# A change to a kernel

A Trainium2 kernel in raw Bass. Each change is traced through the code before it is run; then its result is given, and at the end why.

## The inputs

From the reference program:

~~~python
kernel_name = 'mk_seq_postln_d1_jaxref_r8_ae1b4d'
_drawn_inputs = setup_inputs
def setup_inputs(seed: int=0):
    np.random.seed(seed)
    _w = jnp.asarray
    def _L0_attn_setup():
        import jax, jax.numpy as jnp
        import numpy as np
        D_MODEL = 256
        H = 16
        D_K = D_MODEL // H
        key = jax.random.key(seed)
        ks = jax.random.split(key, 9)
        b, n, d = (2, 256, D_MODEL)
        s = 1.0 / np.sqrt(d)
        return {'x': jax.random.normal(ks[0], (b, n, d), jnp.float32), 'Wq': jax.random.normal(ks[1], (d, d), jnp.float32) * s, 'bq': jax.random.normal(ks[2], (d,), jnp.float32) * 0.01, 'Wk': jax.random.normal(ks[3], (d, d), jnp.float32) * s, 'bk': jax.random.normal(ks[4], (d,), jnp.float32) * 0.01, 'Wv': jax.random.normal(ks[5], (d, d), jnp.float32) * s, 'bv': jax.random.normal(ks[6], (d,), jnp.float32) * 0.01, 'Wo': jax.random.normal(ks[7], (d, d), jnp.float32) * s, 'bo': jax.random.normal(ks[8], (d,), jnp.float32) * 0.01}
    _L0_attn_in = _L0_attn_setup()
    def _L0_ffn_setup():
        import jax, jax.numpy as jnp
        import numpy as np
        B, S, H = (1, 128, 256)
        F = 128
        E = 16
        K = 2
        NS = 1
        ROUTE_SCALE = 1.0
        key = jax.random.key(seed)
        ks = jax.random.split(key, 8)
        def w(k, shape, fan_in):
            return jax.random.normal(k, shape, jnp.float32) * fan_in ** (-0.5)
        return {'hidden_states': jax.random.normal(ks[0], (B, S, H), jnp.float32), 'gate_w': w(ks[1], (H, E), H), 'expert_bias': jnp.zeros((E,), jnp.float32), 'shared_gate_w': w(ks[2], (H, F * NS), H), 'shared_up_w': w(ks[3], (H, F * NS), H), 'shared_down_w': w(ks[4], (F * NS, H), F * NS), 'experts_gate_up': w(ks[5], (E, H, 2 * F), H), 'experts_down': w(ks[6], (E, F, H), F)}
    _L0_ffn_in = _L0_ffn_setup()
    _d = {'L0_attn_x': _L0_attn_in['x'], 'L0_attn_Wq': _L0_attn_in['Wq'], 'L0_attn_bq': _L0_attn_in['bq'], 'L0_attn_Wk': _L0_attn_in['Wk'], 'L0_attn_bk': _L0_attn_in['bk'], 'L0_attn_Wv': _L0_attn_in['Wv'], 'L0_attn_bv': _L0_attn_in['bv'], 'L0_attn_Wo': _L0_attn_in['Wo'], 'L0_attn_bo': _L0_attn_in['bo'], 'L0_ffn_gate_w': _L0_ffn_in['gate_w'], 'L0_ffn_expert_bias': _L0_ffn_in['expert_bias'], 'L0_ffn_shared_gate_w': _L0_ffn_in['shared_gate_w'], 'L0_ffn_shared_up_w': _L0_ffn_in['shared_up_w'], 'L0_ffn_shared_down_w': _L0_ffn_in['shared_down_w'], 'L0_ffn_experts_gate_up': _L0_ffn_in['experts_gate_up'], 'L0_ffn_experts_down': _L0_ffn_in['experts_down']}
    _x0 = _d['L0_attn_x']
    _d['L0_attn_x'] = jax.random.normal(jax.random.fold_in(jax.random.key(seed), 1), (4, 1024, 256), dtype=_x0.dtype)
    del _x0
    return _d
def setup_inputs(seed=0):
    import zlib
    import numpy as np
    out = dict(_drawn_inputs(seed))
    spreads = {'L0_ffn_expert_bias': (0.0, 0.1)}
    factors = {'L0_attn_bq': 8.0, 'L0_attn_bk': 8.0}
    for name, (base, spread) in spreads.items():
        noise = np.random.default_rng([zlib.crc32(name.encode()), seed]).standard_normal(out[name].shape)
        drawn = base * np.exp(spread * noise) if base else spread * noise
        out[name] = jnp.asarray(drawn.astype(out[name].dtype))
    for name, factor in factors.items():
        out[name] = (out[name] * factor).astype(out[name].dtype)
    return out
~~~

## The kernel

This version passes the check below. Parts that the changes do not touch are left out, as marked.

~~~python
from contextlib import ExitStack
import numpy as np
import concourse.bass as bass
from concourse import mybir
F32 = mybir.dt.float32
BF16 = mybir.dt.bfloat16
I32 = mybir.dt.int32
U32 = mybir.dt.uint32
ALU = mybir.AluOpType
ACT = mybir.ActivationFunctionType
AX = mybir.AxisListType
P = 128
B, N, D = 4, 1024, 256
H, DK = 16, 16
DC = D // P
GH = 4
GROUPS = H // GH
GW = GH * DK
STEPS = B * GROUPS
CH = 512
HALVES = N // CH
CT = CH // P
NT = N // P
TILES = B * NT
E, F, TOPK = 16, 128, 2
EPS = 1e-5
NEG = -1e30
PRODUCTS = [(0, 0), (0, 1), (1, 0), (0, 2), (2, 0), (1, 1)]
KS = len(PRODUCTS) * DK
KM = KS + 3
UNITS = [(qc, kt) for qc in range(HALVES) for kt in range(CT * (qc + 1))]
NU = len(UNITS)
DIAG = [u for u, (qc, kt) in enumerate(UNITS) if kt >= CT * qc]
# ... lines 34 to 40 stand in the diff
def wait_count(eng, sem, value):
    if isinstance(value, int) and value <= 0:
        return
    eng.wait_ge(sem, value)
# ... lines 45 to 47 left out
def build(nc, x, xT, Wq, bq, Wk, bk, Wv, bv, Wo, bo, gate_w, expert_bias, sg_w, su_w, sd_w, gu_w, down_w, out):
    with ExitStack() as ctx:
        def sb(name, shape, dt):
            return ctx.enter_context(nc.sbuf_tensor(name, shape, dt))
        def sem(name):
            return ctx.enter_context(nc.semaphore(name))
        def dram(name, shape, dt):
            return nc.dram_tensor(name, shape, dt, kind="Internal").ap()
        qk_parts = dram("qk_parts", (2, 3, B * D, N), BF16)
        y_sorted = dram("y_sorted", (ROWS, D), F32)
        z_sorted = dram("z_sorted", (ROWS, D), F32)
        ps = ctx.enter_context(nc.psum_tensor("ps", [P, 8, CH], F32))
# ... lines 60 to 70 left out
        wgu = sb("wgu", [P, E, DC, 2 * F], F32)
        wdn = sb("wdn", [P, E, D], F32)
        ident = sb("ident", [P, P], F32)
        ident_b = sb("ident_b", [P, P], BF16)
        mask_b = sb("mask_b", [P, P], BF16)
# ... lines 76 to 79 left out
        v_all = sb("v_all", [P, STEPS, NT, GW], F32)
        y_all = v_all[:, :, :, :].rearrange("p a b c -> p (a b c)").rearrange("p (t d) -> p t d", d=D)
        a_all = sb("a_all", [P, STEPS, NT, GW], F32)
        sh_all = a_all[:, :, :, :].rearrange("p a b c -> p (a b c)").rearrange("p (t d) -> p t d", d=D)
        stacks = sb("stacks", [P, 2, 2, GH, N], BF16)
        yT_all = stacks[:, :, :, :, :].rearrange("p a b c d -> p (a b c d)").bitcast(F32) \
            .rearrange("p (c t) -> p c t", c=DC)
        work = sb("work", [P, 8192], F32)
        def piece(at, *dims):
            n = int(np.prod(dims))
            v = work[:, at:at + n]
            if len(dims) == 2:
                v = v.rearrange("p (a b) -> p a b", b=dims[1])
            if len(dims) == 3:
                v = v.rearrange("p (a b c) -> p a b c", b=dims[1], c=dims[2])
            return v
# ... lines 96 to 100 left out
        with ExitStack() as c1:
# ... lines 102 to 113 left out
            big_loaded = sem("big_loaded")
# ... lines 115 to 117 left out
            def _(sp):
                def load(b, half):
                    sp.dma_start(xt[half], xT_v[:, :, bass.ds(b * N + half * CH, CH)]).then_inc(xt_loaded[half], 16)
                def store(b, half):
                    for t in range(4):
                        sp.wait_ge(lo_ready, (2 * b + half) * 4 + t + 1)
                        sp.dma_start(
                            qk_parts[t // 2, :, bass.ds(b * D + (t % 2) * P, P), half * CH:(half + 1) * CH]
                            .rearrange("r p t -> p r t"), parts[t]).then_inc(stored[t], 16)
                load(0, 0)
                with sp.Fori(0, B - 1) as b:
                    sp.wait_ge(v_ready[1], 2 * b)
                    load(b, 1)
                    store(b, 0)
                    sp.wait_ge(v_ready[1], 2 * b + 1)
                    load(b + 1, 0)
                    store(b, 1)
                sp.wait_ge(v_ready[1], 2 * (B - 1))
                load(B - 1, 1)
                store(B - 1, 0)
                store(B - 1, 1)
                for t in range(4):
                    sp.wait_ge(stored[t], 16 * 2 * B)
            @blk.gpsimd
            def _(pool):
                pool.memset(ident[:, :], 0.0).then_inc(const_zeroed, 1)
                pool.memset(ident_b[:, :], 0.0).then_inc(const_zeroed, 1)
                pool.memset(mask_b[:, :], 0.0).then_inc(const_zeroed, 1)
# ... lines 146 to 151 left out
                pool.affine_select(out=ident_b[:, :], in_=ident_b[:, :], compare_op=ALU.not_equal, fill=1.0, base=0,
                                   pattern=[[-1, P]], channel_multiplier=1).then_inc(const_ready, 1)
                pool.affine_select(out=mask_b[:, :], in_=mask_b[:, :], compare_op=ALU.is_ge, fill=NEG, base=0,
# ... lines 155 to 159 left out
                with pool.Fori(0, B) as b:
                    for half in range(2):
                        for t in range(4):
                            pool.wait_ge(mid_ready, (2 * b + half) * 4 + t + 1)
                            pool.tensor_tensor(parts[t][:, 2, :], rest[t], parts[t][:, 1, :],
                                               ALU.subtract).then_inc(lo_ready, 1)
            @blk.scalar
            def _(act):
# ... lines 168 to 173 left out
                act.dma_start(bo_all[:, :], bo.partition_broadcast(P)).then_inc(big_loaded, 16)
                act.dma_start(ebias[:, :], expert_bias.partition_broadcast(P)).then_inc(big_loaded, 16)
                act.dma_start(wo[:, :, :], Wo.rearrange("(c p) n -> p c n", p=P)).then_inc(big_loaded, 16)
                act.dma_start(gate[:, :, :], gate_w.rearrange("(c p) n -> p c n", p=P)).then_inc(big_loaded, 16)
# ... lines 178 to 185 stand in the diff
                    act.wait_ge(proj_ready[t], 2 * b + half + 1)
                    act.wait_ge(stored[t], 16 * (2 * b + half))
                    act.activation(parts[t][:, 0, :], ps[:, t, :], ACT.Identity,
                                   bias=bqk[:, t // 2, t % 2:t % 2 + 1]).then_inc(hi_ready, 1)
                def middle(b, half, t):
                    act.wait_ge(rest_ready[t], 2 * b + half + 1)
                    act.activation(parts[t][:, 1, :], rest[t], ACT.Copy).then_inc(mid_ready, 1)
                with act.Fori(0, B) as b:
                    for half in range(2):
                        high(b, half, 0)
                        for t in range(1, 4):
# ... lines 197 to 203 stand in the diff
                with dve.Fori(0, B) as b:
                    for half in range(2):
                        for t in range(4):
                            dve.wait_ge(hi_ready, (2 * b + half) * 4 + t + 1)
                            dve.scalar_tensor_tensor(rest[t], ps[:, t, :], bqk[:, t // 2, t % 2:t % 2 + 1],
                                                     parts[t][:, 0, :], ALU.add,
                                                     ALU.subtract).then_inc(rest_ready[t], 1)
                        for i in range(2):
                            dve.wait_ge(v_ready[i], 2 * b + half + 1)
                            for j in range(2):
                                tile = half * CT + 2 * i + j
# ... lines 215 to 220 left out
            def _(pe):
                pe.wait_ge(w_loaded, 16 * 6)
                with pe.Fori(0, B) as b:
                    for half in range(2):
                        pe.wait_ge(xt_loaded[half], 16 * b + 16)
                        for t in range(4):
                            pe.wait_ge(rest_ready[t], 2 * b + half)
                            for c in range(DC):
                                mm = pe.matmul(ps[:, t, :], wqk[:, t // 2, c, (t % 2) * P:(t % 2 + 1) * P],
                                               xt[half][:, c, :], start=(c == 0), stop=(c == DC - 1))
                            mm.then_inc(proj_ready[t], 1)
                        for i in range(2):
                            pe.wait_ge(v_copied[i], 2 * b + half)
                            for j in range(2):
                                tt = 2 * i + j
                                for c in range(DC):
                                    mm = pe.matmul(ps[:, 4 + i, j * D:(j + 1) * D],
                                                   xt[half][:, c, tt * P:(tt + 1) * P], wv[:, c, :],
                                                   start=(c == 0), stop=(c == DC - 1))
                            mm.then_inc(v_ready[i], 1)
# ... lines 241 to 270 stand in the diff
            pv_done = sem("pv_done")
            o_copied = sem("o_copied")
            oT_ready = sem("oT_ready")
            recip_ready = sem("recip_ready")
            a_written = sem("a_written")
            vg_ready = sem("vg_ready")
            blk = c2.enter_context(nc.Block())
            @blk.sync
            def _(sp):
                def load_stacks(i, r):
                    for n, (qp, kp) in enumerate(PRODUCTS):
                        for s, (dst, part) in enumerate(((qs, qp), (ks, kp))):
# ... lines 283 to 293 stand in the diff
                for n in range(ROWS * D // (P * 4096)):
# ... lines 295 to 314 stand in the diff
                        .then_inc(vg_ready, 1)
                def mask(i, u):
                    off = P * (UNITS[u][1] - CT * UNITS[u][0])
                    s = (u % PSLOTS) * GH
                    wait_apart(pool, exp_done, 2 * (NU * i + u) + 2, pool_waited)
                    blk_ = probs[:, s:s + GH, off:off + P]
                    pool.affine_select(out=blk_, in_=blk_, compare_op=ALU.is_ge, fill=0.0, base=0,
                                       pattern=[[0, GH], [1, P]], channel_multiplier=-1).then_inc(masked, 1)
                def step(i, r, more=True):
# ... lines 324 to 344 stand in the diff
                        act.wait_ge(score_ready, 2 * (NU * i + u) + pair + 1)
                        act.activation(probs[:, s + 2 * pair:s + 2 * pair + 2, off:CH],
                                       ps[:, SCORE_BANK + 2 * pair:SCORE_BANK + 2 * pair + 2, off:CH],
                                       ACT.Exp, scale=float(DK) ** -0.5).then_inc(exp_done, 1)
                def copy_out(i, qc):
# ... lines 350 to 403 stand in the diff
                    wait_count(dve, a_written, 2 * i + qc)
                    dve.reciprocal(recip[:, :, :], o[:, :, :, DK]).then_inc(recip_ready, 1)
                    dve.wait_ge(recip_ready, 2 * i + qc + 1)
                    dve.tensor_tensor(a_all[:, bass.ds(i, 1), qc * CT:(qc + 1) * CT, :]
                                      .rearrange("p a t (h e) -> p (a t) h e", e=DK), o[:, :, :, 0:DK],
# ... lines 409 to 448 stand in the diff
                    else:
                        pe.wait_ge(exp_done, 2 * (NU * i + u) + 2)
                    if kt == 0:
                        wait_count(pe, o_copied, 2 * i + qc)
                    for h in range(GH):
# ... lines 454 to 517 stand in the diff
        weight = sb("weight", [P, TOPK, TILES], F32)
        row_of = sb("row_of", [P, TOPK, TILES], U32)
        block_expert = sb("block_expert", [P, SLOT_BLOCKS], U32)
        with ExitStack() as c3:
            attn = [piece(1024 * r, CT, D) for r in range(2)]
            attnT = [piece(2048 + 1024 * r, DC, CH) for r in range(2)]
            xr = [piece(4096 + 1024 * r, CT, D) for r in range(2)]
            res = [piece(6144 + 1024 * r, CT, D) for r in range(2)]
            yT = [c3.enter_context(nc.sbuf_tensor(f"yT{r}", [P, DC, CH], F32)) for r in range(2)]
            stats = c3.enter_context(nc.sbuf_tensor("stats", [P, CT, 6], F32))
            moments = c3.enter_context(nc.sbuf_tensor("moments", [P, CT, 2], F32))
            rstd = c3.enter_context(nc.sbuf_tensor("rstd", [P, CT], F32))
            enl = c3.enter_context(nc.sbuf_tensor("enl", [P, CT, E], F32))
# ... lines 531 to 536 stand in the diff
            aT_ready = sem("aT_ready")
            aT_copied = sem("aT_copied")
            wo_ready = sem("wo_ready")
# ... lines 540 to 554 left out
            blk = c3.enter_context(nc.Block())
            def two_stages(eng, front, back):
                front(0, 0, 0)
                with eng.Fori(0, B - 1) as b:
# ... lines 559 to 561 left out
                    back(2 * b + 1, b, 1)
                front(2 * B - 1, B - 1, 1)
                back(2 * B - 2, B - 1, 0)
# ... lines 565 to 574 stand in the diff
                    pool.wait_ge(aT_ready, 2 * b)
                    pool.tensor_copy(attn[r].rearrange("p t (g e) -> p t g e", g=GROUPS),
                                     a_all[:, bass.ds(b * GROUPS, GROUPS), r * CT:(r + 1) * CT, :]
# ... lines 578 to 585 left out
                def back(c, b, r):
# ... lines 587 to 589 left out
                    pool.tensor_copy(yT_all[:, :, bass.ds(c * CH, CH)], yT[r][:, :, :]).then_inc(yT_saved, 1)
                two_stages(pool, front, back)
            @blk.scalar
            def _(act):
                def front(c, b, r):
                    act.wait_ge(aT_ready, c + 1)
                    wait_count(act, wo_ready, 2 * c - 2)
                    act.activation(attnT[r], ps[:, 0:2, :], ACT.Copy).then_inc(aT_copied, 1)
                def back(c, b, r):
                    act.wait_ge(yT_ready, c + 1)
                    act.wait_ge(yT_saved, c)
                    act.activation(yT[r][:, :, :], ps[:, 4:6, :], ACT.Copy).then_inc(yT_copied, 1)
# ... lines 602 to 607 left out
            def _(dve):
# ... lines 609 to 629 left out
                def route(c, b, r):
                    tiles = bass.ds(c * CT, CT)
# ... lines 632 to 650 left out
            def _(pe):
                def project(c, b, r):
                    pe.wait_ge(attn_ready, c + 1)
                    pe.wait_ge(aT_copied, c)
                    for h in range(DC):
                        for t in range(CT):
                            mm = pe.transpose(ps[:, h, t * P:(t + 1) * P], attn[r][:, t, h * P:(h + 1) * P],
# ... lines 658 to 661 left out
                    for i in range(2):
                        for t in (2 * i, 2 * i + 1):
                            for h in range(DC):
                                mm = pe.matmul(ps[:, 2 + i, (t % 2) * D:(t % 2 + 1) * D],
# ... lines 666 to 668 left out
                def back(c, b, r):
                    pe.wait_ge(y_ready, c + 1)
                    pe.wait_ge(yT_copied, c)
                    for h in range(DC):
                        for t in range(CT):
                            mm = pe.transpose(ps[:, 4 + h, t * P:(t + 1) * P], res[r][:, t, h * P:(h + 1) * P],
# ... lines 675 to 678 left out
                    for t in range(CT):
                        for h in range(DC):
                            mm = pe.matmul(ps[:, 6, t * E:(t + 1) * E], yT[r][:, h, t * P:(t + 1) * P], gate[:, h, :],
# ... lines 682 to 684 left out
        with ExitStack() as c4:
# ... lines 686 to 714 left out
            def _(pool):
# ... lines 716 to 725 left out
            def _(act):
# ... lines 727 to 732 left out
            def _(dve):
# ... lines 734 to 787 left out
                with dve.Fori(0, B) as b:
                    for r in range(2):
# ... lines 790 to 794 left out
                        for i in range(2):
                            dve.wait_ge(down_ready, 2 * c + i + 1)
                            tiles = bass.ds(c * CT + 2 * i, 2)
# ... lines 798 to 801 left out
            def _(pe):
# ... lines 803 to 806 left out
                with pe.Fori(0, B) as b:
                    for r in range(2):
                        c = 2 * b + r
                        pe.wait_ge(hid_ready, 2 * b)
                        for w, bank, s in ((wsg, 2 + 2 * r, gate_ready), (wsu, 3 + 2 * r, up_ready)):
                            for h in range(DC):
                                mm = pe.matmul(ps[:, bank, :], w[:, h, :], yT_all[:, h, bass.ds(c * CH, CH)],
# ... lines 814 to 816 left out
                        for i in range(2):
                            pe.wait_ge(shared_done, 2 * c)
                            for t in (2 * i, 2 * i + 1):
                                mm = pe.matmul(ps[:, 6 + i, (t % 2) * D:(t % 2 + 1) * D],
                                               hid[r][:, t * P:(t + 1) * P], wsd[:, :], start=True, stop=True)
                            mm.then_inc(down_ready, 1)
        with ExitStack() as c5:
# ... lines 824 to 860 left out
            def _(sp):
# ... lines 862 to 1016 left out
def kernel(**inputs):
# ... lines 1018 to 1031 left out
    for name in _INS:
        a = _np.ascontiguousarray(given[name])
        arrays[f"in_{name}"] = a
        args.append(nc.dram_tensor(f"in_{name}", a.shape, _mybir.dt.from_np(a.dtype), kind="ExternalInput").ap())
    args.append(nc.dram_tensor("out_0", (B, N, D), _mybir.dt.float32, kind="ExternalOutput").ap())
# ... lines 1037 to 1039 left out
~~~

## The check

Each version is built for the chip and then run in the instruction-level simulator with its race detector on. The run must end, and the outputs must be finite and agree with the reference within bounds. A version can fail by a data race, a semaphore race, a deadlock, NaN or inf, wrong values, a read of memory that it has not written, or a refusal by the build. The simulator fills memory that was never written with NaN and refuses most reads of bytes that still belong to an earlier tile.

## Change 1, to the kernel above

~~~diff
--- before.py
+++ after.py
@@ -34,7 +34,31 @@
 PSLOTS = 3
 MAXES = [(qt, h, half) for qt in range(NT) for h in range(GH) for half in range(qt // CT + 1)]
 NM = len(MAXES)
-MAX_AT = {u: (6 * (u - 1), min(6 * u, NM)) for u in range(1, 9)}
+NM0 = CT * GH
+STACKS = 3
+def unit_width(u):
+    qc, kt = UNITS[u]
+    return CH - max(0, P * (kt - CT * qc))
+def piece_width(n):
+    qt, _, half = MAXES[n]
+    return min(CH, (qt + 1) * P - half * CH)
+def attention_order():
+    main = [("scores", 0, 0), ("scores", 0, 1), ("weigh", -1, 0)]
+    for u in range(NU - 1):
+        main += [("scores", u + 1, 0), ("scores", u + 1, 1), ("weigh", u, 0)]
+    cost = [unit_width(u) * (2 if what == "weigh" else 1) for what, u, _ in main]
+    pieces = [piece_width(n) + 60 for n in range(NM)]
+    order, n, done, spent = [], 0, 0, 0
+    for item, c in zip(main, cost):
+        order.append(item)
+        done += c
+        while n < NM and (spent + pieces[n] / 2) / sum(pieces) <= done / sum(cost):
+            order.append(("max", n, 0))
+            spent += pieces[n]
+            n += 1
+    assert n == NM
+    return order
+ORDER = attention_order()
 SLOT_BLOCKS = TILES * TOPK + E
 PAIRS = SLOT_BLOCKS // 2
 ROWS = SLOT_BLOCKS * P
@@ -178,8 +202,6 @@
                 act.dma_start(wsg[:, :, :], sg_w.rearrange("(c p) n -> p c n", p=P)).then_inc(big_loaded, 16)
                 act.dma_start(wsu[:, :, :], su_w.rearrange("(c p) n -> p c n", p=P)).then_inc(big_loaded, 16)
                 act.dma_start(wsd[:, :], sd_w).then_inc(big_loaded, 16)
-                act.dma_start(wgu[:, :, :, :].rearrange("p e c n -> p (e c) n"),
-                              gu_w.rearrange("e (c p) n -> p (e c) n", p=P)).then_inc(big_loaded, 16)
                 act.dma_start(wdn[:, :, :], down_w.rearrange("e p n -> p e n")).then_inc(big_loaded, 16)
                 act.wait_ge(w_loaded, 16 * 6)
                 def high(b, half, t):
@@ -197,7 +219,7 @@
                             high(b, half, t)
                             middle(b, half, t - 1)
                         middle(b, half, 3)
-                act.wait_ge(big_loaded, 16 * 9)
+                act.wait_ge(big_loaded, 16 * 8)
             @blk.vector
             def _(dve):
                 dve.wait_ge(w_loaded, 16 * 6)
@@ -241,30 +263,33 @@
         with ExitStack() as c2:
             probs = piece(0, PSLOTS * GH, CH)
             vg = [c2.enter_context(nc.sbuf_tensor(f"vg{r}", [P, NT, GH, 32], F32)) for r in range(2)]
+            vg.append(work[:, 6144:7168].rearrange("p (t h e) -> p t h e", t=NT, h=GH))
             oT = [c2.enter_context(nc.sbuf_tensor(f"oT{r}", [P, CH], F32)) for r in range(2)]
-            mT = [c2.enter_context(nc.sbuf_tensor(f"mT{r}", [3 * GH, N], BF16)) for r in range(2)]
+            mT = [c2.enter_context(nc.sbuf_tensor(f"mT{r}", [3 * GH, CH], BF16)) for r in range(2)]
             recip = c2.enter_context(nc.sbuf_tensor("recip", [P, CT, GH], F32))
-            m_lo_half = c2.enter_context(nc.sbuf_tensor("m_lo_half", [P, NT, GH], F32))
-            m_hi_half = c2.enter_context(nc.sbuf_tensor("m_hi_half", [P, CT, GH], F32))
             m_neg = c2.enter_context(nc.sbuf_tensor("m_neg", [P, NT, GH], F32))
-            m_rest = c2.enter_context(nc.sbuf_tensor("m_rest", [P, 2, NT, GH], F32))
+            m_neg_late = c2.enter_context(nc.sbuf_tensor("m_neg_late", [P, CT, GH], F32))
+            m_rest = c2.enter_context(nc.sbuf_tensor("m_rest", [P, NT, GH], F32))
             m_parts = c2.enter_context(nc.sbuf_tensor("m_parts", [P, NT, 3, GH], BF16))
-            zero = piece(PSLOTS * GH * CH, 1024)
-            qs = [stacks[:, r, 0] for r in range(2)]
-            ks = [stacks[:, r, 1] for r in range(2)]
+            zero = piece(7168, 1024)
+            third = wgu[:, :, :, :].rearrange("p e c n -> p (e c n)")[:, 0:2 * GH * N // 2].bitcast(BF16) \
+                .rearrange("p (s h t) -> p s h t", s=2, h=GH)
+            qs = [stacks[:, 0, 0], stacks[:, 1, 0], third[:, 0]]
+            ks = [stacks[:, 0, 1], stacks[:, 1, 1], third[:, 1]]
+            TURN_MAX0 = 6
             SCORE_BANK, MAX_BANK, OUT_BANK, MISC_BANK = 0, 4, 6, 7
             misc_b = ps[:, MISC_BANK, :].bitcast(BF16)
             ones_ready = sem("ones_ready")
             zero_ready = sem("zero_ready")
             zero_stored = sem("zero_stored")
-            stack_loaded = [sem(f"stack_loaded{r}") for r in range(2)]
+            stack_loaded = [sem(f"stack_loaded{r}") for r in range(STACKS)]
             m_loaded = [sem(f"m_loaded{r}") for r in range(2)]
             score_max_ready = sem("score_max_ready")
             reduced = sem("reduced")
             m_step = sem("m_step")
-            m_ready = sem("m_ready")
-            mT_ready = sem("mT_ready")
-            mT_copied = sem("mT_copied")
+            m_ready = [sem(f"m_ready{r}") for r in range(2)]
+            mT_ready = [sem(f"mT_ready{r}") for r in range(2)]
+            mT_copied = [sem(f"mT_copied{r}") for r in range(2)]
             score_ready = sem("score_ready")
             exp_done = sem("exp_done")
             masked = sem("masked")
@@ -283,11 +308,18 @@
                             sp.dma_start(dst[r][n * DK:(n + 1) * DK],
                                          qk_parts[s, part, bass.ds(i * GW, GW), :]
                                          .rearrange("(h d) t -> d h t", d=DK)).then_inc(stack_loaded[r], 16)
-                def load_max(i, r):
-                    sp.wait_ge(mT_copied, i + 1)
+                def load_max(i, r, qc):
+                    sp.wait_ge(mT_copied[qc], i + 1)
                     for part in range(3):
-                        sp.dma_start(qs[r][KS + part:KS + part + 1], mT[r][part * GH:(part + 1) * GH, :])\
-                            .then_inc(m_loaded[r], 16)
+                        sp.dma_start(qs[r][KS + part:KS + part + 1, :, qc * CH:(qc + 1) * CH],
+                                     mT[qc][part * GH:(part + 1) * GH, :]).then_inc(m_loaded[qc], 16)
+                def step(i, r, more=True, load=True):
+                    load_max(i, r, 1)
+                    if more:
+                        if load:
+                            wait_count(sp, pv_done, NU * i)
+                            load_stacks(i + 2, (r + 2) % STACKS)
+                        load_max(i + 1, (r + 1) % STACKS, 0)
                 load_stacks(0, 0)
                 load_stacks(1, 1)
                 sp.wait_ge(zero_ready, 1)
@@ -295,20 +327,21 @@
                     sp.dma_start(y_sorted[n * 16 * P:(n + 1) * 16 * P, :].rearrange("(p a) d -> p (a d)", p=P)
                                  .rearrange("p (a d) -> p a d", a=4),
                                  zero.unsqueeze(1).broadcast_to((P, 4, 1024))).then_inc(zero_stored, 16)
-                load_max(0, 0)
-                with sp.Fori(0, (STEPS - 2) // 2) as j:
-                    for r in range(2):
-                        load_max(2 * j + r + 1, 1 - r)
-                        sp.wait_ge(pv_done, NU * (2 * j + r + 1))
-                        load_stacks(2 * j + r + 2, r)
-                load_max(STEPS - 1, 1)
+                load_max(0, 0, 0)
+                step(0, 0)
+                with sp.Fori(0, 4) as j:
+                    for q in range(STACKS):
+                        step(STACKS * j + q + 1, (q + 1) % STACKS)
+                step(13, 13 % STACKS)
+                step(14, 14 % STACKS, load=False)
+                step(15, 15 % STACKS, more=False)
                 sp.wait_ge(zero_stored, 16 * (ROWS * D // (P * 4096)))
             @blk.gpsimd
             def _(pool):
-                for r in range(2):
+                for r in range(STACKS):
                     pool.memset(vg[r][:, :, :, DK:32], 1.0).then_inc(ones_ready, 1)
                 pool.memset(zero, 0.0).then_inc(zero_ready, 1)
-                pool.wait_ge(ones_ready, 4)
+                pool.wait_ge(ones_ready, 2 * STACKS)
                 def values(i, r):
                     pool.tensor_copy(vg[r][:, :, :, 0:DK],
                                      v_all[:, bass.ds(i, 1)].rearrange("p a t (h e) -> p (a t) h e", e=DK))\
@@ -324,21 +357,22 @@
                     for u in DIAG[:CT]:
                         mask(i, u)
                     if more:
-                        wait_count(pool, pv_done, NU * i)
-                        values(i + 1, 1 - r)
+                        wait_count(pool, pv_done, NU * (i - 1))
+                        values(i + 1, (r + 1) % STACKS)
                     for u in DIAG[CT:]:
                         mask(i, u)
                 values(0, 0)
                 step(0, 0)
-                with pool.Fori(0, (STEPS - 2) // 2) as j:
-                    step(2 * j + 1, 1)
-                    step(2 * j + 2, 0)
-                step(STEPS - 1, 1, more=False)
+                with pool.Fori(0, 4) as j:
+                    for q in range(STACKS):
+                        step(STACKS * j + q + 1, (q + 1) % STACKS)
+                step(13, 13 % STACKS)
+                step(14, 14 % STACKS)
+                step(15, 15 % STACKS, more=False)
             @blk.scalar
             def _(act):
                 def exp(i, u):
-                    qc, kt = UNITS[u]
-                    off = max(0, P * (kt - CT * qc))
+                    off = CH - unit_width(u)
                     s = (u % PSLOTS) * GH
                     wait_count(act, pv_done, NU * i + u - PSLOTS + 1)
                     for pair in range(2):
@@ -350,54 +384,57 @@
                     act.wait_ge(pv_done, NU * i + (CT if qc == 0 else NU))
                     wait_count(act, oT_ready, 2 * i + qc - 1)
                     act.activation(oT[qc][:, :], ps[:, OUT_BANK, :], ACT.Copy).then_inc(o_copied, 1)
-                def copy_max(i, k2, r):
-                    act.wait_ge(mT_ready, i + 1)
-                    wait_count(act, m_loaded[r], 48 * k2)
-                    act.activation(mT[r][:, :], misc_b[0:3 * GH, :], ACT.Copy).then_inc(mT_copied, 1)
-                def step(i, k2, r, prev=True, more=True):
+                def copy_max(i, qc):
+                    act.wait_ge(mT_ready[qc], i + 1)
+                    wait_count(act, m_loaded[qc], 48 * i)
+                    act.activation(mT[qc][:, :], misc_b[0:3 * GH, 0:CH], ACT.Copy).then_inc(mT_copied[qc], 1)
+                def step(i, prev=True, more=True):
                     for u in range(NU):
                         exp(i, u)
-                        if u == 0 and prev:
-                            copy_out(i - 1, 1)
+                        if u == 0:
+                            if prev:
+                                copy_out(i - 1, 1)
+                            copy_max(i, 1)
                         if u == CT:
                             copy_out(i, 0)
-                        if u == NU - 2 and more:
-                            copy_max(i + 1, k2 + r, 1 - r)
-                copy_max(0, 0, 0)
-                step(0, 0, 0, prev=False)
-                with act.Fori(0, (STEPS - 2) // 2) as j:
-                    step(2 * j + 1, j, 1)
-                    step(2 * j + 2, j + 1, 0)
-                step(STEPS - 1, STEPS // 2 - 1, 1, more=False)
+                        if u == TURN_MAX0 + 1 and more:
+                            copy_max(i + 1, 0)
+                copy_max(0, 0)
+                step(0, prev=False)
+                with act.Fori(0, 4) as j:
+                    for q in range(STACKS):
+                        step(STACKS * j + q + 1)
+                step(13)
+                step(14)
+                step(15, more=False)
                 copy_out(STEPS - 1, 1)
             @blk.vector
             def _(dve):
-                def maxima(i, lo, hi):
-                    for n in range(lo, hi):
-                        qt, h, half = MAXES[n]
-                        w = min(CH, (qt + 1) * P - half * CH)
-                        dst = m_lo_half[:, qt, h:h + 1] if half == 0 else m_hi_half[:, qt - CT, h:h + 1]
-                        dve.wait_ge(score_max_ready, NM * i + n + 1)
-                        dve.tensor_reduce(dst, ps[:, MAX_BANK + n % 2, 0:w], AX.X, ALU.max).then_inc(reduced, 1)
-                def max_parts(i):
-                    dve.wait_ge(reduced, NM * (i + 1))
-                    dve.tensor_tensor(m_lo_half[:, CT:NT, :], m_lo_half[:, CT:NT, :], m_hi_half[:, :, :],
-                                      ALU.max).then_inc(m_step, 1)
-                    dve.wait_ge(m_step, 6 * i + 1)
-                    dve.tensor_scalar(m_neg[:, :, :], m_lo_half[:, :, :], -1.0, None, ALU.mult).then_inc(m_step, 1)
-                    dve.wait_ge(m_step, 6 * i + 2)
-                    wait_count(dve, mT_ready, i)
-                    dve.tensor_copy(m_parts[:, :, 0, :], m_neg[:, :, :]).then_inc(m_step, 1)
-                    dve.wait_ge(m_step, 6 * i + 3)
-                    dve.tensor_tensor(m_rest[:, 0], m_neg[:, :, :], m_parts[:, :, 0, :], ALU.subtract)\
-                        .then_inc(m_step, 1)
-                    dve.wait_ge(m_step, 6 * i + 4)
-                    dve.tensor_copy(m_parts[:, :, 1, :], m_rest[:, 0]).then_inc(m_step, 1)
-                    dve.wait_ge(m_step, 6 * i + 5)
-                    dve.tensor_tensor(m_rest[:, 1], m_rest[:, 0], m_parts[:, :, 1, :], ALU.subtract)\
-                        .then_inc(m_step, 1)
-                    dve.wait_ge(m_step, 6 * i + 6)
-                    dve.tensor_copy(m_parts[:, :, 2, :], m_rest[:, 1]).then_inc(m_ready, 1)
+                def maximum(i, n):
+                    qt, h, half = MAXES[n]
+                    dst = m_neg[:, qt, h:h + 1] if half == 0 else m_neg_late[:, qt - CT, h:h + 1]
+                    dve.wait_ge(score_max_ready, NM * i + n + 1)
+                    dve.tensor_reduce(dst, ps[:, MAX_BANK + n % 2, 0:piece_width(n)], AX.X, ALU.max,
+                                      negate=True).then_inc(reduced, 1)
+                def max_parts(i, qc):
+                    tiles = slice(qc * CT, (qc + 1) * CT)
+                    done = 7 * i + 3 * qc
+                    dve.wait_ge(reduced, NM * i + (NM if qc else NM0))
+                    if qc:
+                        dve.tensor_tensor(m_neg[:, tiles, :], m_neg[:, tiles, :], m_neg_late[:, :, :], ALU.min)\
+                            .then_inc(m_step, 1)
+                        done += 1
+                        dve.wait_ge(m_step, done)
+                    wait_count(dve, mT_ready[qc], i)
+                    dve.tensor_copy(m_parts[:, tiles, 0, :], m_neg[:, tiles, :]).then_inc(m_step, 1)
+                    dve.wait_ge(m_step, done + 1)
+                    dve.tensor_tensor(m_rest[:, tiles, :], m_neg[:, tiles, :], m_parts[:, tiles, 0, :],
+                                      ALU.subtract).then_inc(m_step, 1)
+                    dve.wait_ge(m_step, done + 2)
+                    dve.tensor_copy(m_parts[:, tiles, 1, :], m_rest[:, tiles, :]).then_inc(m_step, 1)
+                    dve.wait_ge(m_step, done + 3)
+                    dve.tensor_tensor(m_parts[:, tiles, 2, :], m_rest[:, tiles, :], m_parts[:, tiles, 1, :],
+                                      ALU.subtract).then_inc(m_ready[qc], 1)
                 def normalise(i, qc):
                     o = ps[:, MISC_BANK, :].rearrange("p (t h e) -> p t h e", t=CT, e=32)
                     dve.wait_ge(oT_ready, 2 * i + qc + 1)
@@ -409,40 +446,46 @@
                                       recip[:, :, :].unsqueeze(3).broadcast_to((P, CT, GH, DK)), ALU.mult)\
                         .then_inc(a_written, 1)
                 def step(i, prev=True, more=True):
-                    for u in range(NU):
-                        if more and u in MAX_AT:
-                            maxima(i + 1, *MAX_AT[u])
-                        if u == 1 and prev:
+                    max_parts(i, 1)
+                    for what, u, _ in ORDER:
+                        if what == "max" and more:
+                            maximum(i + 1, u)
+                        if what == "max" and u == NM0 - 1 and more:
+                            max_parts(i + 1, 0)
+                        if what == "weigh" and u == 1 and prev:
                             normalise(i - 1, 1)
-                        if u == 5:
+                        if what == "weigh" and u == 5:
                             normalise(i, 0)
-                        if u == 9 and more:
-                            max_parts(i + 1)
-                for r in range(2):
-                    dve.memset(stacks[KS:KM, r, 1], 1.0).then_inc(ones_ready, 1)
-                maxima(0, 0, NM)
-                max_parts(0)
+                for r in range(STACKS):
+                    dve.memset(ks[r][KS:KM], 1.0).then_inc(ones_ready, 1)
+                for n in range(NM):
+                    maximum(0, n)
+                    if n == NM0 - 1:
+                        max_parts(0, 0)
                 step(0, prev=False)
-                with dve.Fori(0, (STEPS - 2) // 2) as j:
-                    step(2 * j + 1)
-                    step(2 * j + 2)
-                step(STEPS - 1, more=False)
+                with dve.Fori(0, 4) as j:
+                    for q in range(STACKS):
+                        step(STACKS * j + q + 1)
+                step(13)
+                step(14)
+                step(15, more=False)
                 normalise(STEPS - 1, 1)
             @blk.tensor
             def _(pe):
-                pe.wait_ge(ones_ready, 4)
-                def scores(i, r, u):
+                pe.wait_ge(ones_ready, 2 * STACKS)
+                def scores(i, r, u, pair):
                     qc, kt = UNITS[u]
-                    off = max(0, P * (kt - CT * qc))
-                    for pair in range(2):
-                        wait_count(pe, exp_done, 2 * (NU * i + u) + pair - 1)
-                        for h in (2 * pair, 2 * pair + 1):
-                            mm = pe.matmul(ps[:, SCORE_BANK + h, off:CH], ks[r][0:KM, h, kt * P:(kt + 1) * P],
-                                           qs[r][0:KM, h, qc * CH + off:(qc + 1) * CH], start=True, stop=True)
-                        mm.then_inc(score_ready, 1)
+                    off = CH - unit_width(u)
+                    if pair == 0 and kt == 0:
+                        pe.wait_ge(m_loaded[qc], 48 * i + 48)
+                    wait_count(pe, exp_done, 2 * (NU * i + u) + pair - 1)
+                    for h in (2 * pair, 2 * pair + 1):
+                        mm = pe.matmul(ps[:, SCORE_BANK + h, off:CH], ks[r][0:KM, h, kt * P:(kt + 1) * P],
+                                       qs[r][0:KM, h, qc * CH + off:(qc + 1) * CH], start=True, stop=True)
+                    mm.then_inc(score_ready, 1)
                 def weigh(i, r, u):
                     qc, kt = UNITS[u]
-                    off = max(0, P * (kt - CT * qc))
+                    off = CH - unit_width(u)
                     s = (u % PSLOTS) * GH
                     if u in DIAG:
                         pe.wait_ge(masked, len(DIAG) * i + DIAG.index(u) + 1)
@@ -454,64 +497,70 @@
                         mm = pe.matmul(ps[32 * h:32 * h + 32, OUT_BANK, off:CH], vg[r][:, kt, h, :],
                                        probs[:, s + h, off:CH], start=(kt == 0), stop=(kt == CT * (qc + 1) - 1))
                     mm.then_inc(pv_done, 1)
-                def maxima(i, r, lo, hi):
-                    for n in range(lo, hi):
-                        qt, h, half = MAXES[n]
-                        w = min(CH, (qt + 1) * P - half * CH)
-                        dst = ps[:, MAX_BANK + n % 2, 0:w]
-                        wait_count(pe, reduced, NM * i + n - 1)
-                        diag = half == qt // CT
-                        mm = pe.matmul(dst, qs[r][0:KS, h, qt * P:(qt + 1) * P],
-                                       ks[r][0:KS, h, half * CH:half * CH + w], start=True, stop=not diag)
-                        if diag:
-                            mm = pe.matmul(dst[:, w - P:w], ident_b[:, :], mask_b[:, :], start=False, stop=True)
-                        mm.then_inc(score_max_ready, 1)
-                def turn_max(i):
-                    pe.wait_ge(m_ready, i + 1)
-                    wait_count(pe, a_written, 2 * i - 1)
-                    for qt in range(NT):
-                        mm = pe.transpose(misc_b[0:3 * GH, qt * P:(qt + 1) * P],
-                                          m_parts[:, qt].rearrange("p r h -> p (r h)"), ident_b[:, :])
-                    mm.then_inc(mT_ready, 1)
-                def turn_out(i, qc):
+                def maximum(i, r, n):
+                    qt, h, half = MAXES[n]
+                    w = piece_width(n)
+                    dst = ps[:, MAX_BANK + n % 2, 0:w]
+                    wait_count(pe, reduced, NM * i + n - 1)
+                    diag = half == qt // CT
+                    mm = pe.matmul(dst, qs[r][0:KS, h, qt * P:(qt + 1) * P],
+                                   ks[r][0:KS, h, half * CH:half * CH + w], start=True, stop=not diag)
+                    if diag:
+                        mm = pe.matmul(dst[:, w - P:w], ident_b[:, :], mask_b[:, :], start=False, stop=True)
+                    mm.then_inc(score_max_ready, 1)
+                def turn_max(i, qc):
+                    pe.wait_ge(m_ready[qc], i + 1)
+                    if qc == 0:
+                        wait_count(pe, a_written, 2 * i - 1)
+                    else:
+                        pe.wait_ge(mT_copied[0], i + 1)
+                    for t in range(CT):
+                        mm = pe.transpose(misc_b[0:3 * GH, t * P:(t + 1) * P],
+                                          m_parts[:, qc * CT + t].rearrange("p r h -> p (r h)"), ident_b[:, :])
+                    mm.then_inc(mT_ready[qc], 1)
+                def turn_out(i, qc, m_i=None):
                     pe.wait_ge(o_copied, 2 * i + qc + 1)
-                    if qc == 1:
-                        pe.wait_ge(mT_copied, i + 2 if not isinstance(i, int) else min(i + 2, STEPS))
+                    if m_i is not None:
+                        pe.wait_ge(mT_copied[1], m_i + 1)
                     wait_count(pe, a_written, 2 * i + qc)
                     for t in range(CT):
                         mm = pe.transpose(ps[:, MISC_BANK, t * P:(t + 1) * P], oT[qc][:, t * P:(t + 1) * P],
                                           ident[:, :])
                     mm.then_inc(oT_ready, 1)
-                def step(i, k2, r, prev=True, more=True):
-                    pe.wait_ge(m_loaded[r], 48 * k2 + 48)
+                def step(i, k3, r, prev=True, more=True):
                     pe.wait_ge(vg_ready, i + 1)
-                    scores(i, r, 0)
-                    if prev:
-                        weigh(i - 1, 1 - r, NU - 1)
-                    for u in range(NU):
-                        if u + 1 < NU:
-                            scores(i, r, u + 1)
-                        if more and u in MAX_AT:
-                            if MAX_AT[u][0] == 0:
-                                pe.wait_ge(stack_loaded[1 - r], 192 * (k2 + r) + 192)
-                            maxima(i + 1, 1 - r, *MAX_AT[u])
-                        if u + 1 < NU:
-                            weigh(i, r, u)
-                        if u == 1 and prev:
-                            turn_out(i - 1, 1)
-                        if u == 5:
-                            turn_out(i, 0)
-                        if u == 9 and more:
-                            turn_max(i + 1)
+                    if more:
+                        pe.wait_ge(stack_loaded[(r + 1) % STACKS], 192 * (k3 + (r + 1) // STACKS) + 192)
+                    for what, u, pair in ORDER:
+                        if what == "scores":
+                            scores(i, r, u, pair)
+                        if what == "max" and more:
+                            maximum(i + 1, (r + 1) % STACKS, u)
+                        if what == "weigh":
+                            if u >= 0:
+                                weigh(i, r, u)
+                            elif prev:
+                                weigh(i - 1, (r - 1) % STACKS, NU - 1)
+                            if u == 0:
+                                turn_max(i, 1)
+                            if u == 1 and prev:
+                                turn_out(i - 1, 1, i)
+                            if u == 5:
+                                turn_out(i, 0, None if prev else i)
+                            if u == TURN_MAX0 and more:
+                                turn_max(i + 1, 0)
                 pe.wait_ge(stack_loaded[0], 192)
-                maxima(0, 0, 0, NM)
-                turn_max(0)
+                for n in range(NM):
+                    maximum(0, 0, n)
+                turn_max(0, 0)
                 step(0, 0, 0, prev=False)
-                with pe.Fori(0, (STEPS - 2) // 2) as j:
-                    step(2 * j + 1, j, 1)
-                    step(2 * j + 2, j + 1, 0)
-                step(STEPS - 1, STEPS // 2 - 1, 1, more=False)
-                weigh(STEPS - 1, 1, NU - 1)
+                with pe.Fori(0, 4) as j:
+                    for q in range(STACKS):
+                        step(STACKS * j + q + 1, j + (q + 1) // STACKS, (q + 1) % STACKS)
+                step(13, 4, 13 % STACKS)
+                step(14, 4, 14 % STACKS)
+                step(15, 5, 15 % STACKS, more=False)
+                weigh(STEPS - 1, 15 % STACKS, NU - 1)
                 turn_out(STEPS - 1, 1)
         scores_all = sb("scores_all", [P, TILES, E], F32)
         chosen = sb("chosen", [P, TOPK, TILES], F32)
@@ -531,6 +580,7 @@
             biased = c3.enter_context(nc.sbuf_tensor("biased", [P, CT, E], F32))
             top = c3.enter_context(nc.sbuf_tensor("top", [P, CT, 8], F32))
             top_at = c3.enter_context(nc.sbuf_tensor("top_at", [P, CT, 8], U32))
+            wgu_loaded = sem("wgu_loaded")
             x_loaded = [sem(f"x_loaded{r}") for r in range(2)]
             xb_ready = sem("xb_ready")
             attn_ready = sem("attn_ready")
@@ -565,10 +615,13 @@
                 back(2 * B - 1, B - 1, 1)
             @blk.sync
             def _(sp):
+                sp.dma_start(wgu[:, :, :, :].rearrange("p e c n -> p (e c) n"),
+                             gu_w.rearrange("e (c p) n -> p (e c) n", p=P)).then_inc(wgu_loaded, 16)
                 with sp.Fori(0, B) as b:
                     for r in range(2):
                         sp.wait_ge(res_ready, 2 * b)
                         sp.dma_start(xr[r], x_v[:, bass.ds(b * NT + r * CT, CT), :]).then_inc(x_loaded[r], 16)
+                sp.wait_ge(wgu_loaded, 16)
             @blk.gpsimd
             def _(pool):
                 def front(c, b, r):
~~~

### Trace

1. Hunks in order.
 - Constants: `MAX_AT` goes. `NM0 = 16`, `STACKS = 3`, `unit_width`, `piece_width` and `ORDER` arrive.
 - Phase 1: the `wgu` DMA leaves ACT, and the `big_loaded` wait drops from 16*9 to 16*8.
 - c2 buffers: `vg[2]` in `work` 6144:7168, `zero` moved to 7168, `third` inside `wgu`, `mT` halved, `m_neg_late` new, `m_rest` smaller. `m_ready`, `mT_ready` and `mT_copied` become pairs, and `stack_loaded` has three.
 - SP: `load_max` by half, `load_stacks(i+2)` into a third slot.
 - Pool: three `vg` slots, `NU * (i - 1)`.
 - ACT: `copy_max(i, qc)` at u=0 and u=7.
 - DVE: negated reduce, `max_parts(i, qc)`, interleaving by `ORDER`.
 - PE: the same order, `turn_max(i, qc)` in MISC bank 7.
 - c3: SP loads `wgu` with `wgu_loaded`.

2. `ORDER`. UNITS has u=0..3 (qc 0) and u=4..11 (qc 1), so NU=12. MAXES has 16 pieces for qt<4 and 32 after, so NM=48 and `NM0 = CT * GH` = 16 is the qt<4 count. Widths sum to 4608, so the total cost is 4608*2 + 4608*2 = 18432. The pieces sum to 18432 + 48*60 = 21312. At the end the right side is 1, and the last piece's midpoint is below 1, so the assert holds. Piece 15 has midpoint 5508+286 = 5794, or 0.272. Cumulative cost is 4608 (0.250) after scores 3 and 5120 (0.278) after weigh 2. Piece 15 therefore follows weigh 2, well before `TURN_MAX0 = 6`.

3. Space and views. `probs` ends at 12*512 = 6144. `vg[2]` needs 8*4*32 = 1024 elements, ending at 7168, and `zero` ends at 8192. All three are disjoint. `wgu` holds 16*2*256 = 8192 floats per partition; `third` takes 4096 floats = 8192 bf16 = 2*4*1024. New c2 tensors shrink: `mT` 4096 to 2048 bytes, and the max buffers shrink too. No growth.

4. Who else touches `wgu` during c2? The early DMA is removed; the ACT list then has bo, ebias, wo, gate, wsg, wsu, wsd, wdn = 8, matching `16 * 8`. The reload is in c3 after c2's Block, and SP ends with `sp.wait_ge(wgu_loaded, 16)`. The printed c3 and c4 lines do not read `wgu`; c5 is left out and comes after that wait. The Block boundary is what separates the c2 reads from the reload, as it also separates `work`, which c3 reuses as `attn`.

5. Loop coverage. Step 0, then 3j+q+1 for j=0..3, q=0..2 gives 1..12, then 13, 14, 15. Slot `(q+1)%3` equals i%3. SP loads stacks 0 and 1, then i+2 for i=0..13, hence 2..15; `load=False` at 14 is right. PE waits `192 * (k3 + (r+1)//3) + 192`: for i=2, k3=0, r=2 it is 384, the second load of slot 0 (stack 3). For i=14, k3=4, r=2 it is 1152, the sixth load of slot 0 (stack 15). Both agree.

6. Is a stack overwritten while read? `load_stacks(i+2)` fills the slot of i-1 after `pv_done >= 12i`, which is weigh(i-1, 11). PE issues that after scores(i-1, 11) and all maxima of i-1, and the Trainium skill's TensorE page says matmuls start and complete in program order. Closed by `wait_count(sp, pv_done, NU * i)`. Rows 96..98 of `ks` are set once by DVE for three slots, and `load_stacks` writes only rows 0..95.

7. `vg`. Pool's `values(i+1)` writes slot (i-2)%3 after `pv_done >= 12(i-1)`, hence after weigh(i-2, 11). PE's late weigh(i-1, 11) uses another slot. `ones_ready` gets 3 from Pool and 3 from DVE, equal to `2 * STACKS`. At i=1 the wait value is 0, harmless.

8. Max arithmetic. `negate=True` with ALU.max gives -max; halves combine by `ALU.min` of negatives, which is -max of both. If the flag negates the reduction result, values match the old `m_neg`. The builder's definition is not printed; the name and the use of min agree with that meaning. `m_step` per i: qc 0 adds 3, qc 1 adds 4, giving 7. For i=1 qc 0 starts at 7 and waits 8, 9, 10; qc 1 starts at 10 and waits 11, then 12, 13, 14. Counts agree. `reduced` waits are 48i+16 and 48i+48, exactly the own reductions.

9. Overwrites of max data. `m_parts` tiles of qc are rewritten after `mT_ready[qc] >= i`, the earlier transposes. The same wait covers `m_rest`, since PE had waited for `m_ready[qc]`, incremented by its last reader. `m_neg` and `m_neg_late` are read by instructions whose `m_step` is waited before the next `maximum`. Step i calls `max_parts(i, 1)` before any `maximum(i + 1, …)`, so the late half is not lost.

10. MISC bank 7, order in step i: turn_max(i,1), turn_out(i-1,1), turn_out(i,0), turn_max(i+1,0).
 - turn_max(i,1) waits `mT_copied[0] >= i+1`, the ACT read of turn_max(i,0).
 - turn_out(i-1,1) waits `mT_copied[1] >= i+1`.
 - turn_out(i,0) waits `a_written >= 2i`, normalise(i-1,1).
 - turn_max(i+1,0) waits `a_written >= 2i+1`, normalise(i,0).
 - In step 0, turn_out(0,0) receives `m_i` = 0 and waits `mT_copied[1] >= 1`. The last turn_out(15,1) waits `a_written >= 31`.
 Each handover is covered, so no two engines meet in the bank.

11. Could the new placement deadlock? At step i, ACT does exp(i,0), copy_out(i-1,1), copy_max(i,1). PE reaches turn_max(i,1) after scores(i,1), which needs exp(i,0) only, and after weigh(i,0), which needs `o_copied >= 2i` from copy_out(i-1,1) and one Pool mask. DVE has done max_parts(i,1) at the head. PE never needs exp(i,1) before turn_max(i,1). For the other one, ACT does exp(i,7) then copy_max(i+1,0); PE does scores 7, weigh 6, turn_max(i+1,0), and only scores 9 needs exp 8. Normalise at DVE's weigh 1 and 5 follows PE's turn_out at the same items, and maxima before those items need only reductions before them. No cycle.

12. SP order. load_max(i,1) waits ACT's u=0 copy; load_max(i+1,0) waits the u=7 copy. PE's scores(i,4) needs `m_loaded[1] >= 48i+48`, met from the first; scores(i+1,0) needs `m_loaded[0] >= 48i+96`, met from the second. Can a later trio help fill an earlier count? copy_max waits `m_loaded[qc] >= 48 * i` before writing `mT[qc]`, and the next DMAs wait for that copy, so one trio is in flight per semaphore.

13. Does the DMA of columns 512:1024 in rows 96..98 race with scores u=0..3 of the same step? Those matmuls read `qs[r][0:KM, h, 0:512]` with `off` inside that half; the DMA writes `qc * CH:(qc + 1) * CH` with qc=1. The bytes are disjoint for every h, though interleaved across heads. Each half has its own semaphore. Maxima read rows 0..95 only.

14. PSUM and probs. Maximum n reuses bank 4+n%2 after `reduced >= NM*i+n-1`, the reduction of n-2. Scores pair p waits for the preceding exp of that pair. exp(i,u) waits for `pv_done` of weigh u-3. Moving maxima between two pairs leaves banks 0..3 untouched, and each diagonal two-matmul group stays adjacent in its own bank.

15. Weighing. Every slot, count and bank handover closes. The riskiest new access is the third stack living in `wgu`, closed by removing the early load, `wait_count(sp, pv_done, NU * i)` for slot reuse, and the c3 reload ending in `sp.wait_ge(wgu_loaded, 16)`. What remains open is the exact meaning of `negate=True` and helper lines not printed. The forecast is that the version passes.

Verdict before the run: it passes the check (chance of passing: 88 in 100).

### Result

The version passed the check.

## Why change 1 passed

A near version deadlocked:

~~~text
DeadlockException: Deadlock detected!
simulate(): machine quiescent with 22 timeline(s) still parked — deadlock:
  Core 0: ACT waits for PE, PE waits for ACT.
  The program has branches, so an instruction said to be still to come may never run.
  Core 0: ACT is stuck at I-1233 (RegisterAlu, just before kernel.py:390): mT_ready1 (Sem141) is 1 and must be >= 2. PE I-3823 (Matmult, kernel.py:518) would add 1, but comes 8 instructions after I-3814, where PE is stuck; 5 more instructions would add to it.
[cut]
~~~

From that version to this one:

~~~diff
--- before.py
+++ after.py
@@ -393,7 +393,7 @@
                         exp(i, u)
                         if u == 0:
-                            copy_max(i, 1)
                             if prev:
                                 copy_out(i - 1, 1)
+                            copy_max(i, 1)
                         if u == CT:
                             copy_out(i, 0)
~~~

The tightest place is ACT's order at u=0. PE's stream at the start of step i runs scores 0, weigh(i-1, 11), scores 1, weigh(i, 0), then `turn_max(i, 1)`. Since kt is 0, weigh(i, 0) waits, after `masked` and before its matmuls, at `wait_count(pe, o_copied, 2 * i + qc)`, that is 2i. That count comes from `copy_out(i - 1, 1)` on ACT. So the copy out must stand before `copy_max(i, 1)`, which waits `act.wait_ge(mT_ready[qc], i + 1)` for a transpose that PE issues only after weigh(i, 0). This version places `copy_max(i, 1)` after `copy_out(i - 1, 1)`.

The near version swaps the two. At i=1, ACT waits for `mT_ready1` >= 2 while it is 1. PE's I-3823 would add to it but comes after I-3814, where PE is stuck. The wait at I-3814 is not named; it is likely `o_copied` >= 2, whose missing increment is ACT's `copy_out(0, 1)`. Step 0 escapes, because `prev=False` means no copy out and the `o_copied` value is 0.

The deciding rule comes from the code: each engine stream here meets its waits in order, and two streams must not each hold the increment that the other needs. The message reports exactly such an ACT and PE cycle.

The trace in hindsight. The forecast was right. Step 11 decided it: it put copy_out before copy_max on ACT and found that weigh(i,0) "needs `o_copied >= 2i` from copy_out(i-1,1)". Step 15 ranked the third stack in `wgu` as the riskiest access, while the near version broke at step 11's order. The recount holds: 18432, 21312, 5794, 192*6 = 1152 and 7 `m_step` increments per step. Step 8 guessed what `negate=True` does; the passing values support that reading. Step 4 rested on left-out c5 lines for who reads `wgu`; the pass shows no fault there in the simulator. The chip itself: not run.

To carry over. When a second wait-and-copy is placed beside an existing one on an engine, check in the partner engine's stream which of the two increments it needs first, using a middle trip, since the first trip may skip the wait.
